# A change to a kernel

A Trainium2 kernel in raw Bass. Each change is traced through the code before it is run; then its result is given, and at the end why.

## The inputs

The reference program's inputs, by name, type and shape:

~~~text
L0_attn_x: float32 [2, 1024, 128]
L0_attn_W_attn: float32 [128, 384]
L0_attn_b_attn: float32 [384]
L0_attn_W_proj: float32 [128, 128]
L0_attn_b_proj: float32 [128]
L0_ffn_Wqkv: float32 [6, 128, 3072]
L0_ffn_q_scale: float32 [6, 64]
L0_ffn_k_scale: float32 [6, 64]
L0_ffn_Wo: float32 [6, 1024, 128]
L0_ffn_ln_g: float32 [6, 128]
L0_ffn_ln_b: float32 [6, 128]
L0_ffn_W1: float32 [6, 128, 682]
L0_ffn_b1: float32 [6, 682]
L0_ffn_W2: float32 [6, 341, 128]
L0_ffn_b2: float32 [6, 128]
~~~

## The kernel

This version passes the check below. Parts that the changes do not touch are left out, as marked.

~~~python
import concourse.bass as bass
from concourse import mybir
from contextlib import ExitStack
B, N, C, P = 2, 1024, 128, 128
TILES = B * N // P
PER_SEQ = N // P
DEPTH, HEADS, WIN = 6, 16, 32
D = 64
DA = C // HEADS
INNER = HEADS * D
FF = int(C * 4 * 2 / 3)
KEYS = WIN + P
FF_CHUNKS = [(0, 128), (128, 128), (256, FF - 256)]
CHUNKS = HEADS // 2
SUPER = 4
SUPERS = TILES // SUPER
HB = 8 * D
PAR = 9
EPS = 1e-5
class Stage:
    def __init__(self, first):
        self.first = first
        self.K = DA if first else D
        self.half = 8 * self.K
    def heads(self, c):
        if self.first:
            return 0, [(2 * c, 2 * c), (2 * c + 1, 2 * c + 1)]
        return 64 * (c % 2), [(g, 2 * g + c % 2) for g in (2 * (c // 2), 2 * (c // 2) + 1)]
    def column(self, head):
        return (head % 8) * self.K
def turn(t, c, opening):
    return t * 10 + (c - (0 if opening else 1) if c < 3 else c if c < 7 else 8)
def out_turn(t, half, closing):
    return t * 10 + (7 if half == 0 else 9 if closing else 12)
QK_AT, V_AT = [0, 1, 2, 4], [3, 5]
PROJECT = {0: 0, 1: 1, 3: 2, 4: 3, 5: 4, 7: 5}
SQUARE = {0: 0, 1: 1, 3: 2, 5: 3}
ROTARY = {1: 0, 2: 1, 4: 2, 6: 3}
VALUES = {4: 0, 7: 1}
LATE = (3, 7)
HEADS_T = {3: 0, 5: 1, 7: 2}
FIRST, LAYER = Stage(True), Stage(False)
def build(nc, x, Wa, ba, Wp, bp, Wqkv, Wo, scales, W1, W2, par, rope, ident, identb, mask, select, out):
    f32, bf16 = mybir.dt.float32, mybir.dt.bfloat16
    ALU, ACT, AX = mybir.AluOpType, mybir.ActivationFunctionType, mybir.AxisListType
    ctx = ExitStack()
    with ctx:
        def sb(name, shape, dt=f32):
            return ctx.enter_context(nc.sbuf_tensor(name, shape, dt))
        def sem(name):
            return ctx.enter_context(nc.semaphore(name))
        x_nat = sb("x_nat", [P, TILES, C])
        y_nat = sb("y_nat", [P, TILES, C])
        ln_nat = sb("ln_nat", [P, TILES, C])
        xA = sb("xA", [C, TILES + 1, P + 1])
        xB = sb("xB", [C, TILES + 1, P + 1])
        wa = sb("wa", [C, 3 * C])
        wp = sb("wp", [C // 2, 2, C])
        bias_a = sb("bias_a", [P, 3 * C])
        bias_p = sb("bias_p", [P, C])
        wqkv = sb("wqkv", [C, 3 * INNER])
        wo = sb("wo", [P, CHUNKS, C])
        w1 = sb("w1", [C, 2 * FF])
        w2 = sb("w2", [P, 3, C])
        vec = sb("vec", [P, PAR])
        scl = sb("scl", [P, 4, D])
        rope0 = sb("rope0", [P, 4, PER_SEQ, D])
        ropeL = sb("ropeL", [P, 4, TILES, D])
        idf = sb("idf", [P, P])
        idb = sb("idb", [P, P], mybir.dt.uint16)
        sel = sb("sel", [P, HEADS])
        shared = sb("shared", [P, 2 * HEADS * KEYS])
        kEach = shared[:, :].rearrange("p (a h k) -> p a h k", a=2, h=HEADS)
        msk = sb("msk", [P, TILES, KEYS], mybir.dt.uint16)
        follows = sb("follows", [P, TILES])
        half_neg = sb("half_neg", [P, TILES])
        xs = sb("xs", [C, 2, P])
        sq = sb("sq", [P, 2, HB])
        n2 = sb("n2", [P, 2, 8])
        n2c = sb("n2c", [P, 2, 8])
        rn = sb("rn", [P, 2, 8])
        tc_ = sb("tc_", [P, 2, HB])
        ts_ = sb("ts_", [P, 2, HB])
        tsum = sb("tsum", [P, 2, HB])
        w_nat = sb("w_nat", [P, 2, HB])
        qT = sb("qT", [P, 2, 8, P])
        kT = sb("kT", [P, 2, 8, KEYS])
        v = sb("v", [P, 2, INNER])
        vprev = sb("vprev", [WIN, 2, INNER])
        nmax = sb("nmax", [P, 2, HEADS])
        prob = sb("prob", [P, 2, 2, KEYS])
        lsum = sb("lsum", [P, 2, HEADS])
        linv = sb("linv", [P, 2, HEADS])
        pT = sb("pT", [P, 2, 2, P])
        pTprev = sb("pTprev", [WIN, 2, 2, WIN])
        o_nat = sb("o_nat", [P, 2, HB])
        oT = sb("oT", [P, 2, HB])
        xf = sb("xf", [C, 2, SUPER, P])
        xn = sb("xn", [P, SUPER, C])
        xnT = sb("xnT", [C, 2, SUPER * P])
        gl = sb("gl", [P, 2, SUPER * P])
        hid = shared[:, 0:2 * 3 * SUPER * P].rearrange("p (a i q) -> p a i q", a=2, i=3)
        stats = sb("stats", [P, TILES, 6])
        mv = sb("mv", [P, TILES, 2])
        veps = sb("veps", [P, TILES])
        rstd = sb("rstd", [P, TILES])
        bank = [ctx.enter_context(nc.psum_tensor(f"bank{i}", [P, 512], f32)) for i in range(8)]
        PJ, SB, PT, OB, TP, YB = bank[0:2], bank[2:4], bank[4], bank[5], bank[6], bank[7]
        phase = sem("phase")
        x_loaded, c_loaded = sem("x_loaded"), sem("c_loaded")
        scl_loaded, qkv_loaded, wo_loaded = sem("scl_loaded"), sem("qkv_loaded"), sem("wo_loaded")
        ffn_loaded = sem("ffn_loaded")
        edge = sem("edge")
        init_done = sem("init_done")
        rope_ready = sem("rope_ready")
        xs_ready = sem("xs_ready")
        pj_ready = sem("pj_ready")
        pj_act = sem("pj_act")
        pj_dve = sem("pj_dve")
        n2_ready = sem("n2_ready")
        pool_step = sem("pool_step")
        w_ready = sem("w_ready")
        tp_full, tp_free = sem("tp_full"), sem("tp_free")
        prev_ready = sem("prev_ready")
        s_ready = sem("s_ready")
        max_ready = sem("max_ready")
        p_ready = sem("p_ready")
        pt_full, pt_free = sem("pt_full"), sem("pt_free")
        pv_done = sem("pv_done")
        linv_ready = sem("linv_ready")
        o_evac = sem("o_evac")
        wo_done = sem("wo_done")
        y_free = sem("y_free")
        a_qkv = sem("a_qkv")
        k_each = sem("k_each")
        a_pj = sem("a_pj")
        ln_step, ln_pow = sem("ln_step"), sem("ln_pow")
        lnT_full, lnT_free = sem("lnT_full"), sem("lnT_free")
        f_x, f_t1, f_st, f_eps, f_pow, f_xn, f_t2, f_xnT = (sem(n) for n in (
            "f_x", "f_t1", "f_st", "f_eps", "f_pow", "f_xn", "f_t2", "f_xnT"))
        f_gate, f_act, f_up, f_hid, f_down, f_out = (sem(n) for n in (
            "f_gate", "f_act", "f_up", "f_hid", "f_down", "f_out"))
        out_ready, out_stored = sem("out_ready"), sem("out_stored")
        CONSTS = 16 * 9
        def at_least(eng, s, value):
            if not (isinstance(value, int) and value <= 0):
                eng.wait_ge(s, value)
        def begin(eng, k):
            at_least(eng, phase, 4 * k)
        def end(eng):
            eng.drain().then_inc(phase, 1)
        T1, T2, GATE, UP, DOWN = bank[0:2], bank[6], bank[2:4], bank[4:6], bank[7]
        def tiles(eng, tile, close, base):
            tile(base, 0, 0, True, False)
            tile(base + 1, 1, 1, False, False)
            with eng.Fori(1, TILES // 2 - 1) as i:
                tile(base + i * 2, i * 2, 0, False, False)
                tile(base + i * 2 + 1, i * 2 + 1, 1, False, False)
            tile(base + TILES - 2, TILES - 2, 0, False, False)
            tile(base + TILES - 1, TILES - 1, 1, False, True)
            close(base + TILES - 1, TILES - 1, 1)
        block = ctx.enter_context(nc.Block())
        @block.sync
        def _(eng):
            for s in range(SUPERS):
                eng.dma_start(x_nat[:, s * SUPER:(s + 1) * SUPER, :],
                              x[s * SUPER * P:(s + 1) * SUPER * P, :].rearrange("(t p) c -> p t c", p=P)
                              ).then_inc(x_loaded, 16)
            for dst, src in ((idf[:, :], ident), (idb[:, :], identb), (wa[:, :], Wa), (wp[:, :, :], Wp.rearrange("(h p) c -> p h c", h=2)),
                             (bias_a[:, :], ba), (bias_p[:, :], bp), (msk[:, :, :], mask),
                             (rope0[:, :, :, :], rope), (sel[:, :], select)):
                eng.dma_start(dst, src).then_inc(c_loaded, 16)
            for l in range(DEPTH):
                if l:
                    eng.wait_ge(rope_ready, 4 * l)
                eng.dma_start(scl[:, :, :], scales[l, :, :, :]).then_inc(scl_loaded, 16)
                if l:
                    eng.wait_ge(pj_ready, 6 * TILES * l)
                eng.dma_start(wqkv[:, :], Wqkv[l, :, :]).then_inc(qkv_loaded, 16)
                if l:
                    eng.wait_ge(wo_done, 2 * TILES * (l + 1))
                eng.dma_start(wo[:, :, :], Wo[l, :, :].rearrange("(i p) c -> p i c", p=P)).then_inc(wo_loaded, 16)
                if l:
                    eng.wait_ge(f_out, SUPERS * l)
                eng.dma_start(w1[:, :], W1[l, :, :]).then_inc(ffn_loaded, 16)
                eng.dma_start(w2[:, :, :], W2[l, :, :].rearrange("(i p) c -> p i c", p=P)).then_inc(ffn_loaded, 16)
                eng.dma_start(vec[:, :], par[l, :, :]).then_inc(ffn_loaded, 16)
            for s in range(SUPERS):
                eng.wait_ge(out_ready, s + 1)
                eng.dma_start(out[s * SUPER * P:(s + 1) * SUPER * P, :].rearrange("(t p) c -> p t c", p=P),
                              x_nat[:, s * SUPER:(s + 1) * SUPER, :]).then_inc(out_stored, 16)
            eng.wait_ge(out_stored, 16 * SUPERS)
        @block.gpsimd
        def _(eng):
            nc.gpsimd.memset(half_neg[:, :], -0.5).then_inc(init_done, 1)
            nc.gpsimd.memset(w_nat[:, :, :], 0.0).then_inc(init_done, 1)
            nc.gpsimd.memset(kT[:, :, :, :], 0.0).then_inc(init_done, 1)
            nc.gpsimd.memset(v[:, :, :], 0.0).then_inc(init_done, 1)
            nc.gpsimd.memset(xA[:, :, :], 0.0).then_inc(init_done, 1)
            nc.gpsimd.memset(xB[:, :, :], 0.0).then_inc(init_done, 1)
            nc.gpsimd.memset(o_nat[:, :, 0:P], 0.0).then_inc(init_done, 1)
            nc.gpsimd.memset(follows[:, :], 1.0).then_inc(init_done, 1)
            eng.wait_ge(init_done, 8)
            nc.gpsimd.memset(follows[:, 0:TILES:PER_SEQ], 0.0).then_inc(init_done, 1)
            eng.wait_ge(init_done, 9)
            def pow_rstd(k):
                eng.wait_ge(ln_step, 2 * k + 1)
                nc.gpsimd.tensor_tensor(rstd[:, :], veps[:, :], half_neg[:, :], ALU.pow).then_inc(ln_pow, 1)
            def rotate(q_idx):
                for j in range(4):
                    r, Q = j % 2, q_idx + j
                    eng.wait_ge(pj_dve, Q + 1)
                    nc.gpsimd.tensor_tensor(tsum[:, r, :], tc_[:, r, :], ts_[:, r, :], ALU.add)
                    nc.gpsimd.tensor_scalar(n2c[:, r, :], n2[:, r, :], 1e-24, None, ALU.max).then_inc(pool_step, 1)
                    eng.wait_ge(pool_step, 2 * Q + 1)
                    nc.gpsimd.tensor_tensor(rn[:, r, :], n2c[:, r, :], half_neg[:, 0:8], ALU.pow).then_inc(pool_step, 1)
                    eng.wait_ge(pool_step, 2 * Q + 2)
                    at_least(eng, tp_free, TILES + Q - 1)
                    nc.gpsimd.tensor_tensor(
                        w_nat[:, r, :].rearrange("p (h d) -> p h d", d=D), tsum[:, r, :].rearrange("p (h d) -> p h d", d=D),
                        rn[:, r, :].rearrange("p (h o) -> p h o", o=1).to_broadcast([P, 8, D]), ALU.mult).then_inc(w_ready, 1)
            pow_rstd(0)
            end(eng)
            begin(eng, 1)
            def split_keys(t, p):
                for c in range(CHUNKS):
                    if c == 0:
                        eng.wait_ge(tp_free, t + 1)
                        eng.wait_ge(prev_ready, t * 2 + 2)
                    nc.gpsimd.tensor_tensor(
                        kEach[:, p, 2 * c:2 * c + 2, :],
                        kT[:, p, 0, :].rearrange("p (o k) -> p o k", o=1).to_broadcast([P, 2, KEYS]),
                        sel[:, 2 * c:2 * c + 2].rearrange("p (h o) -> p h o", o=1).to_broadcast([P, 2, KEYS]),
                        ALU.mult).then_inc(k_each, 1)
            split_keys(0, 0)
            split_keys(1, 1)
            with eng.Fori(1, TILES // 2) as i:
                split_keys(i * 2, 0)
                split_keys(i * 2 + 1, 1)
            end(eng)
            begin(eng, 2)
            pow_rstd(1)
            pow_rstd(2)
            end(eng)
            begin(eng, 3)
            eng.wait_ge(c_loaded, CONSTS)
            with eng.Fori(0, DEPTH) as l:
                eng.wait_ge(scl_loaded, (l + 1) * 16)
                for k in range(4):
                    nc.gpsimd.tensor_tensor(
                        ropeL[:, k, :, :].rearrange("p (b t) d -> p b (t d)", b=B),
                        rope0[:, k, :, :].rearrange("p (o t) d -> p o (t d)", o=1).to_broadcast([P, B, PER_SEQ * D]),
                        ropeS(scl, k, P, B), ALU.mult).then_inc(rope_ready, 1)
                rotate(l * (TILES * 4))
                with eng.Fori(1, TILES) as n:
                    rotate((l * TILES + n) * 4)
                for s in range(SUPERS):
                    F = l * SUPERS + s
                    eng.wait_ge(f_eps, F + 1)
                    nc.gpsimd.tensor_tensor(rstd[:, 0:SUPER], veps[:, 0:SUPER], half_neg[:, 0:SUPER], ALU.pow
                                            ).then_inc(f_pow, 1)
            pow_rstd(3)
        @block.scalar
        def _(eng):
            def lnT(k):
                for s in range(SUPERS):
                    K = k * SUPERS + s
                    eng.wait_ge(lnT_full, K + 1)
                    src = bank[s][:, :].rearrange("p (t q) -> p t q", t=SUPER)
                    tl = slice(s * SUPER, (s + 1) * SUPER)
                    nc.scalar.activation(xA[:, tl, 1:P + 1], src, ACT.Copy)
                    for j in range(SUPER):
                        n = s * SUPER + j + 1
                        if n % PER_SEQ:
                            nc.scalar.activation(xA[:, n, 0:1], src[:, j, P - 1:P], ACT.Copy)
            def copy_input(n, p, shift):
                lo = C // 2
                nc.scalar.activation(xs[0:lo, p, :], xA[0:lo, n, 1:P + 1], ACT.Copy).then_inc(xs_ready, 1)
                a = 0 if shift else 1
                nc.scalar.activation(xs[lo:C, p, :], xA[lo:C, n, a:P + a], ACT.Copy).then_inc(xs_ready, 1)
            def shifted(l, s):
                lo, tl = C // 2, slice(s * SUPER, (s + 1) * SUPER)
                eng.wait_ge(y_free, (l + 1) * TILES + (s + 1) * SUPER)
                if s >= 2:
                    eng.wait_ge(edge, l + 1)
                    eng.wait_ge(f_t1, l * SUPERS + s - 1)
                nc.scalar.activation(xf[0:lo, s % 2, :, :], xB[0:lo, tl, 1:P + 1], ACT.Copy).then_inc(f_x, 1)
                nc.scalar.activation(xf[lo:C, s % 2, :, :], xB[lo:C, tl, 0:P], ACT.Copy).then_inc(f_x, 1)
            def exps(t, p, c, opening):
                st = stage[0]
                G, r = t * 8 + c, c % 2
                eng.wait_ge(max_ready, G + 1)
                at_least(eng, pt_full, (turn(t, c - 2, opening) if c >= 2 else turn(t - 1, c + 6, False)) + 1)
                for h, (g, head) in enumerate(st.heads(c)[1]):
                    last = nc.scalar.activation(
                        prob[:, r, h, :], SB[r][:, h * KEYS:(h + 1) * KEYS], ACT.Exp,
                        bias=nmax[:, p, 2 * c + h:2 * c + h + 1], accum_out=lsum[:, p, head:head + 1])
                last.then_inc(p_ready, 1)
            def square(t, j, fresh=False):
                J, Q = (t - TILES) * 6 + QK_AT[j], (t - TILES) * 4 + j
                eng.wait_ge(pj_ready, J + 1)
                if not (fresh and j < 2):
                    eng.wait_ge(n2_ready, Q - 1)
                nc.scalar.activation(sq[:, j % 2, :], PJ[QK_AT[j] % 2][:, :], ACT.Square).then_inc(pj_act, 1)
            def values(t, p, j):
                J = (t - TILES) * 6 + V_AT[j]
                eng.wait_ge(pj_ready, J + 1)
                eng.wait_ge(pv_done, (t - 1) * 8)
                eng.wait_ge(prev_ready, t * 2)
                nc.scalar.activation(v[:, p, j * HB:(j + 1) * HB], PJ[V_AT[j] % 2][:, :], ACT.Copy).then_inc(pj_act, 1)
            def heads_out_T(t, half, closing):
                eng.wait_ge(pt_full, out_turn(t, half, closing) + 1)
                at_least(eng, wo_done, (t - 1) * 2 + half + 1)
                rows, cols = (C // 2, P) if stage[0].first else (P, HB)
                nc.scalar.activation(oT[0:rows, half, 0:cols], PT[0:rows, 0:cols], ACT.Copy).then_inc(pt_free, 1)
            def heads_T(t, p, j):
                Q = TILES + (t - TILES) * 4 + j
                eng.wait_ge(tp_full, Q + 1)
                eng.wait_ge(s_ready, (t - 1) * 8)
                eng.wait_ge(prev_ready, t * 2)
                src = TP[:, :].rearrange("p (g q) -> p g q", g=4)
                g0 = 4 * (j // 2)
                dst = qT[:, p, g0:g0 + 4, :] if j % 2 == 0 else kT[:, p, g0:g0 + 4, WIN:KEYS]
                nc.scalar.activation(dst, src, ACT.Copy).then_inc(tp_free, 1)
            def heads_T_first(t, p):
                at_least(eng, s_ready, (t - 1) * 8)
                at_least(eng, prev_ready, t * 2)
                eng.wait_ge(tp_full, t + 1)
                nc.scalar.activation(qT[:, p, 0, :], TP[:, 0:P], ACT.Copy, scale=DA ** -0.5)
                nc.scalar.activation(kT[:, p, 0, WIN:KEYS], TP[:, P:2 * P], ACT.Copy).then_inc(tp_free, 1)
            stage = [FIRST]
            eng.wait_ge(init_done, 9)
            lnT(0)
            end(eng)
            begin(eng, 1)
            copy_input(0, 0, False)
            heads_T_first(0, 0)
            exps(0, 0, 0, True)
            def tile_first(t, n, p, opening, closing):
                if not closing:
                    copy_input(n + 1, 1 - p, False)
                for c in range(CHUNKS):
                    if c < CHUNKS - 1:
                        exps(t, p, c + 1, opening)
                    elif not closing:
                        exps(t + 1, 1 - p, 0, False)
                    if c == 2 and not closing:
                        heads_T_first(t + 1, 1 - p)
                    if c == 2 and not opening:
                        heads_out_T(t - 1, 1, False)
                    if c == 6:
                        heads_out_T(t, 0, False)
            tiles(eng, tile_first, lambda t, n, p: heads_out_T(t, 1, True), 0)
            end(eng)
            begin(eng, 2)
            lnT(1)
            end(eng)
            stage[0] = LAYER
            begin(eng, 3)
            with eng.Fori(0, DEPTH) as l:
                t0 = TILES + l * TILES
                copy_input(0, 0, True)
                square(t0, 0, True)
                square(t0, 1, True)
                square(t0, 2, True)
                values(t0, 0, 0)
                heads_T(t0, 0, 0)
                heads_T(t0, 0, 1)
                square(t0, 3, True)
                values(t0, 0, 1)
                exps(t0, 0, 0, True)
                def tile(t, n, p, opening, closing):
                    if not closing:
                        copy_input(n + 1, 1 - p, True)
                    for c in range(CHUNKS):
                        if c < CHUNKS - 1:
                            exps(t, p, c + 1, opening)
                        elif not closing:
                            exps(t + 1, 1 - p, 0, False)
                        if c == 0 and opening:
                            heads_T(t, p, 2)
                        if c == 1:
                            heads_T(t, p, 3)
                        if not closing:
                            if c in SQUARE:
                                square(t + 1, SQUARE[c])
# ... lines 387 to 394 left out
                def close(t, n, p):
                    shifted(l, 0)
                    shifted(l, 1)
                    heads_out_T(t, 1, True)
                tiles(eng, tile, close, t0)
                eng.wait_ge(ffn_loaded, (l + 1) * 48)
                def normed_T(s):
                    F = l * SUPERS + s
                    eng.wait_ge(f_t2, F + 1)
                    if s >= 2:
                        eng.wait_ge(f_up, (F - 1) * 3)
                    nc.scalar.activation(xnT[:, s % 2, :], T2[:, :], ACT.Identity, scale=vec[:, 0:1],
                                         bias=vec[:, 1:2]).then_inc(f_xnT, 1)
                def gate(s, i):
                    m = FF_CHUNKS[i][1]
                    k, r = (l * SUPERS + s) * 3 + i, (s * 3 + i) % 2
                    eng.wait_ge(f_gate, k + 1)
                    if s * 3 + i >= 2:
                        eng.wait_ge(f_hid, k - 1)
                    nc.scalar.activation(gl[0:m, r, :], GATE[r][0:m, :], ACT.Gelu,
                                         bias=vec[0:m, 5 + i:6 + i]).then_inc(f_act, 1)
# ... lines 416 to 433 left out
        def _(eng):
            def norms(src, k, tl=range(TILES)):
# ... lines 436 to 444 left out
                fst[0] += 1
                nc.vector.tensor_scalar(veps[:, :], mv[:, :, 1], EPS, None, ALU.add).then_inc(ln_step, 1)
                eng.wait_ge(ln_pow, k + 1)
                for n in tl:
# ... lines 449 to 451 left out
            fst = [1]
            def maxima(t, p, c):
                G, r = t * 8 + c, c % 2
                eng.wait_ge(s_ready, G + 1)
                if c == 0:
                    at_least(eng, p_ready, (t - 1) * 8)
                nc.vector.tensor_reduce(nmax[:, p, 2 * c:2 * c + 2],
                                        SB[r][:, 0:2 * KEYS].rearrange("p (h k) -> p h k", h=2),
                                        AX.X, ALU.max, negate=True).then_inc(max_ready, 1)
            def probs_T(t, c, opening):
                G, r = t * 8 + c, c % 2
                eng.wait_ge(pt_full, turn(t, c, opening) + 1)
                at_least(eng, pv_done, G - 1)
                nc.vector.tensor_copy(pT[:, r, :, :], PT[:, 0:2 * P].rearrange("p (h q) -> p h q", h=2))
                nc.vector.tensor_copy(pTprev[:, r, :, :],
                                      PT[0:WIN, 2 * P:2 * P + 2 * WIN].rearrange("p (h q) -> p h q", h=2)
                                      ).then_inc(pt_free, 1)
            def heads_out(t, p, half):
                H, w = t * 2 + half, stage[0].K
                eng.wait_ge(pv_done, t * 8 + 4 * half + 4)
                hs = slice(8 * half, 8 * half + 8)
                nc.vector.reciprocal(linv[:, p, hs], lsum[:, p, hs]).then_inc(linv_ready, 1)
                eng.wait_ge(linv_ready, H + 1)
                nc.vector.tensor_tensor(
                    o_nat[:, half, 0:w * 8].rearrange("p (h d) -> p h d", d=w),
                    OB[:, 0:w * 8].rearrange("p (h d) -> p h d", d=w),
                    linv[:, p, hs].rearrange("p (h o) -> p h o", o=1).to_broadcast([P, 8, w]),
                    ALU.mult).then_inc(o_evac, 1)
            def residual(t, n):
                eng.wait_ge(wo_done, t * 2 + 2)
                if stage[0].first:
                    nc.vector.tensor_tensor(y_nat[:, n, :], YB[:, 0:C], bias_p[:, :], ALU.add).then_inc(y_free, 1)
                else:
                    nc.vector.tensor_tensor(xB[:, n + 1, 0:1], YB[:, P - 1:P], xA[:, n, P:P + 1], ALU.add)
                    nc.vector.tensor_tensor(xB[:, n, 1:P + 1], YB[:, 0:P], xA[:, n, 1:P + 1], ALU.add
                                            ).then_inc(y_free, 1)
            def copy_prev(t, n, p):
                at_least(eng, s_ready, (t - 1) * 8)
                at_least(eng, pv_done, (t - 1) * 8)
                nc.vector.tensor_scalar(kT[:, p, :, 0:WIN], kT[:, 1 - p, :, P:KEYS], follows[:, bass.ds(n, 1)], None, ALU.mult).then_inc(prev_ready, 1)
                nc.vector.tensor_copy(vprev[:, p, :], v[P - WIN:P, 1 - p, :]).then_inc(prev_ready, 1)
            def rotary(t, n, j, fresh=False):
                i = t - TILES
                Q, r, pj = i * 4 + j, j % 2, PJ[QK_AT[j] % 2]
                eng.wait_ge(pj_act, i * 6 + QK_AT[j] + 1)
                if not (fresh and j < 2):
                    eng.wait_ge(w_ready, Q - 1)
                heads3 = "p (h d) -> p h d"
                nc.vector.tensor_reduce(n2[:, r, :], sq[:, r, :].rearrange(heads3, d=D), AX.X, ALU.add
                                        ).then_inc(n2_ready, 1)
                k = 2 * (j % 2)
                nc.vector.tensor_tensor(
                    tc_[:, r, :].rearrange(heads3, d=D), pj[:, :].rearrange(heads3, d=D),
                    ropeL[:, k, n, :].rearrange("p (o d) -> p o d", o=1).to_broadcast([P, 8, D]), ALU.mult)
                for a in range(2):
                    lo, hi = a * (D // 2), (1 - a) * (D // 2)
                    last = nc.vector.tensor_tensor(
                        ts_[:, r, :].rearrange(heads3, d=D)[:, :, lo:lo + D // 2],
                        pj[:, :].rearrange(heads3, d=D)[:, :, hi:hi + D // 2],
                        ropeL[:, k + 1, n, lo:lo + D // 2].rearrange("p (o d) -> p o d", o=1
                                                                     ).to_broadcast([P, 8, D // 2]), ALU.mult)
                last.then_inc(pj_dve, 1)
            def qkv_first(t, p):
                eng.wait_ge(a_pj, t + 1)
                at_least(eng, tp_free, t)
                at_least(eng, pv_done, (t - 1) * 8)
                at_least(eng, prev_ready, t * 2)
                nc.vector.tensor_tensor(w_nat[:, 0, 0:2 * C], PJ[0][:, 0:2 * C], bias_a[:, 0:2 * C], ALU.add
                                        ).then_inc(a_qkv, 1)
                nc.vector.tensor_tensor(v[:, p, 0:C], PJ[0][:, 2 * C:3 * C], bias_a[:, 2 * C:3 * C], ALU.add
                                        ).then_inc(a_qkv, 1)
            stage = [FIRST]
            eng.wait_ge(x_loaded, 16 * SUPERS)
            norms(x_nat, 0)
            end(eng)
            begin(eng, 1)
            eng.wait_ge(c_loaded, CONSTS)
            copy_prev(0, 0, 0)
            qkv_first(0, 0)
            maxima(0, 0, 0)
            maxima(0, 0, 1)
            def tile_first(t, n, p, opening, closing):
                for c in range(CHUNKS):
                    if c == 1 and not opening:
                        heads_out(t - 1, 1 - p, 1)
                    if c == 5:
                        heads_out(t, p, 0)
                    if c not in LATE:
                        probs_T(t, c, opening)
                    if c < CHUNKS - 2:
                        maxima(t, p, c + 2)
                    elif not closing:
                        maxima(t + 1, 1 - p, c + 2 - CHUNKS)
                    if c in LATE:
                        probs_T(t, c, opening)
                    if c == 1 and not closing:
                        qkv_first(t + 1, 1 - p)
                    if c == 3 and not closing:
                        eng.wait_ge(tp_free, t + 1)
                        eng.wait_ge(a_qkv, t * 2 + 2)
                        copy_prev(t + 1, n + 1, 1 - p)
                    if c == 4 and not opening:
                        residual(t - 1, n - 1)
            def close(t, n, p):
                heads_out(t, p, 1)
                residual(t, n)
            tiles(eng, tile_first, close, 0)
            end(eng)
            begin(eng, 2)
            norms(y_nat, 1)
            eng.wait_ge(ln_step, 4)
            for n in range(TILES):
                last = nc.vector.tensor_tensor(x_nat[:, n, :], x_nat[:, n, :], ln_nat[:, n, :], ALU.add)
            last.then_inc(f_st, 1)
            eng.wait_ge(f_st, fst[0])
# ... lines 567 to 572 left out
            with eng.Fori(0, DEPTH) as l:
# ... lines 574 to 582 left out
                def tile(t, n, p, opening, closing):
                    for c in range(CHUNKS):
# ... lines 585 to 590 left out
                        if c < CHUNKS - 2:
                            maxima(t, p, c + 2)
                        elif not closing:
                            maxima(t + 1, 1 - p, c + 2 - CHUNKS)
                        if c in LATE:
# ... lines 596 to 604 left out
                def norm_stats(s):
                    F = l * SUPERS + s
                    eng.wait_ge(f_t1, F + 1)
                    for j in range(SUPER):
                        last = nc.vector.bn_stats(stats[:, j, :], T1[s % 2][:, j * C:(j + 1) * C])
                    eng.drain()
                    for j in range(SUPER):
                        last = nc.vector.bn_aggr(mv[:, j, :], stats[:, j, :])
                    last.then_inc(f_st, 1)
                    eng.wait_ge(f_st, F + 1 + base_st)
                    nc.vector.tensor_scalar(veps[:, 0:SUPER], mv[:, 0:SUPER, 1], EPS, None, ALU.add).then_inc(f_eps, 1)
                def norm(s):
                    F = l * SUPERS + s
                    eng.wait_ge(f_pow, F + 1)
                    if s:
                        eng.wait_ge(f_t2, F)
                    for j in range(SUPER):
                        last = nc.vector.tensor_scalar(xn[:, j, :], T1[s % 2][:, j * C:(j + 1) * C], mv[:, j, 0:1],
                                                       rstd[:, j:j + 1], ALU.subtract, ALU.mult)
                    last.then_inc(f_xn, 1)
                def hidden(s, i):
                    m = FF_CHUNKS[i][1]
                    k, r = (l * SUPERS + s) * 3 + i, (s * 3 + i) % 2
                    eng.wait_ge(f_act, k + 1)
                    eng.wait_ge(f_up, k + 1)
                    nc.vector.scalar_tensor_tensor(hid[0:m, s % 2, i, :], UP[r][0:m, :], vec[0:m, 2 + i:3 + i],
                                                   gl[0:m, r, :], ALU.add, ALU.mult).then_inc(f_hid, 1)
                def output(s):
                    eng.wait_ge(f_down, l * SUPERS + s + 1)
                    y4 = DOWN[:, :].rearrange("p (t q) -> p t q", t=SUPER)
                    t4 = slice(s * SUPER, (s + 1) * SUPER)
                    nc.vector.scalar_tensor_tensor(xA[:, s * SUPER + 1:(s + 1) * SUPER + 1, 0:1], y4[:, :, P - 1:P],
                                                   vec[:, 8:9], xB[:, t4, P:P + 1], ALU.add, ALU.add)
                    nc.vector.scalar_tensor_tensor(xA[:, t4, 1:P + 1], y4, vec[:, 8:9], xB[:, t4, 1:P + 1],
                                                   ALU.add, ALU.add).then_inc(f_out, 1)
                def close(t, n, p):
                    eng.wait_ge(y_free, t0 + PER_SEQ)
                    nc.vector.memset(xB[:, PER_SEQ, 0:1], 0.0).then_inc(edge, 1)
                    norm_stats(0)
                    heads_out(t, p, 1)
                    norm(0)
                    norm_stats(1)
                    residual(t, n)
# ... lines 648 to 673 left out
            eng.wait_ge(f_st, at + 2)
            nc.vector.tensor_scalar(veps[:, :], mv[:, :, 1], EPS, None, ALU.add).then_inc(ln_step, 1)
            eng.wait_ge(ln_pow, 4)
            for n in range(TILES):
# ... lines 678 to 681 left out
            for s in range(SUPERS):
                t4 = slice(s * SUPER, (s + 1) * SUPER)
                nc.vector.tensor_tensor(x_nat[:, t4, :], x_nat[:, t4, :], ln_nat[:, t4, :], ALU.add).then_inc(out_ready, 1)
        @block.tensor
        def _(eng):
            def transposes(src, k):
                for s in range(SUPERS):
                    for j in range(SUPER):
                        last = nc.tensor.transpose(bank[s][:, j * P:(j + 1) * P], src(s * SUPER + j), idf[:, :])
                    last.then_inc(lnT_full, 1)
            def scores(t, n, p, c):
                st = stage[0]
                G, r = t * 8 + c, c % 2
                base, pair = st.heads(c)
                if c == 0:
                    eng.wait_ge(tp_free, t + 1 if st.first else TILES + (t - TILES) * 4 + 2)
                    eng.wait_ge(prev_ready, t * 2 + 2)
                if st.first:
                    eng.wait_ge(k_each, t * CHUNKS + c + 1)
                if c == 4 and not st.first:
                    eng.wait_ge(tp_free, TILES + (t - TILES) * 4 + 4)
                at_least(eng, p_ready, G - 1)
                nc.tensor.matmul(SB[r][:, 0:2 * KEYS], idb[:, :].bitcast(bf16),
                                 msk[:, n, :].bitcast(bf16).rearrange("p (o k) -> p o k", o=1).to_broadcast([P, 2, KEYS]),
                                 start=True, stop=False, skip_group_check=True)
                for h, (g, head) in enumerate(pair):
                    lhs, rhs = ((qT[:, p, 0, :], kEach[:, p, g, :]) if st.first else
                                (qT[base:base + D, p, g, :], kT[base:base + D, p, g, :]))
                    last = nc.tensor.matmul(SB[r][:, h * KEYS:(h + 1) * KEYS], lhs, rhs, start=False, stop=True,
                                            skip_group_check=True)
                last.then_inc(s_ready, 1)
            def transpose_probs(t, c, opening):
                G, r = t * 8 + c, c % 2
                eng.wait_ge(p_ready, G + 1)
                at_least(eng, pt_free, turn(t, c, opening))
                for h in range(2):
                    nc.tensor.transpose(PT[:, h * P:(h + 1) * P], prob[:, r, h, WIN:KEYS], idf[:, :])
                for h in range(2):
                    last = nc.tensor.transpose(PT[0:WIN, 2 * P + h * WIN:2 * P + (h + 1) * WIN],
                                               prob[0:WIN, r, h, 0:WIN], idf[0:WIN, 0:WIN])
                last.then_inc(pt_full, 1)
            def weigh_values(t, p, c, opening):
                st = stage[0]
                eng.wait_ge(pt_free, turn(t, c, opening) + 1)
                if c == 0:
                    at_least(eng, o_evac, t * 2)
                    if st.first:
                        eng.wait_ge(a_qkv, t * 2 + 2)
                    else:
                        eng.wait_ge(pj_act, (t - TILES) * 6 + V_AT[0] + 1)
                if c == 4:
                    eng.wait_ge(o_evac, t * 2 + 1)
                    if not st.first:
                        eng.wait_ge(pj_act, (t - TILES) * 6 + V_AT[1] + 1)
                r = c % 2
                for h, (g, head) in enumerate(st.heads(c)[1]):
                    a, vc = st.column(head), slice(head * st.K, (head + 1) * st.K)
                    nc.tensor.matmul(OB[:, a:a + st.K], pT[:, r, h, :], v[:, p, vc], start=True, stop=False,
                                     skip_group_check=True)
                    last = nc.tensor.matmul(OB[0:WIN, a:a + st.K], pTprev[:, r, h, :], vprev[:, p, vc],
                                            start=False, stop=True, skip_group_check=True)
                last.then_inc(pv_done, 1)
            def project(t, p, x, fresh=False):
                i = t - TILES
                if x == 0:
                    eng.wait_ge(xs_ready, t * 2 + 2)
                if not (fresh and x < 2):
                    eng.wait_ge(pj_act, i * 6 + x - 1)
                    if x in (0, 2, 3, 4):
                        eng.wait_ge(pj_dve, i * 4 + {0: 0, 2: 1, 3: 2, 4: 3}[x])
                col = [0, INNER, HB, 2 * INNER, INNER + HB, 2 * INNER + HB][x]
                nc.tensor.matmul(PJ[x % 2][:, :], xs[:, p, :], wqkv[:, col:col + HB], start=True, stop=True
                                 ).then_inc(pj_ready, 1)
            def transpose_heads(t, j):
                Q = (t - TILES) * 4 + j
                eng.wait_ge(w_ready, Q + 1)
                eng.wait_ge(tp_free, TILES + Q)
                for i in range(4):
                    last = nc.tensor.transpose(TP[:, i * P:(i + 1) * P], w_nat[:, j % 2, i * P:(i + 1) * P], idf[:, :])
                last.then_inc(tp_full, 1)
            def project_first(t, p):
                eng.wait_ge(xs_ready, t * 2 + 2)
                at_least(eng, a_qkv, t * 2)
                nc.tensor.matmul(PJ[0][:, 0:3 * C], xs[:, p, :], wa[:, :], start=True, stop=True).then_inc(a_pj, 1)
            def transpose_first(t):
                eng.wait_ge(a_qkv, t * 2 + 1)
                at_least(eng, tp_free, t)
                for i in range(2):
                    last = nc.tensor.transpose(TP[:, i * P:(i + 1) * P], w_nat[:, 0, i * P:(i + 1) * P], idf[:, :])
                last.then_inc(tp_full, 1)
            def transpose_out(t, half, closing):
                eng.wait_ge(o_evac, t * 2 + half + 1)
                eng.wait_ge(pt_free, out_turn(t, half, closing))
                for i in range(1 if stage[0].first else 4):
                    last = nc.tensor.transpose(PT[:, i * P:(i + 1) * P], o_nat[:, half, i * P:(i + 1) * P], idf[:, :])
                last.then_inc(pt_full, 1)
            def project_out(t, half, closing):
                eng.wait_ge(pt_free, out_turn(t, half, closing) + 1)
                if half == 0:
                    at_least(eng, y_free, t)
                if stage[0].first:
                    nc.tensor.matmul(YB[:, 0:C], oT[0:C // 2, half, 0:P], wp[:, half, :], start=half == 0,
                                     stop=half == 1).then_inc(wo_done, 1)
                    return
                for i in range(4):
                    last = nc.tensor.matmul(YB[:, 0:P], wo[:, 4 * half + i, :], oT[:, half, i * P:(i + 1) * P],
                                            start=half == 0 and i == 0, stop=half == 1 and i == 3)
                last.then_inc(wo_done, 1)
            def tile(t, n, p, opening, closing):
                for c in range(CHUNKS):
                    if c not in LATE:
                        transpose_probs(t, c, opening)
                    if c < CHUNKS - 2:
                        scores(t, n, p, c + 2)
                    elif not closing:
                        scores(t + 1, n + 1, 1 - p, c + 2 - CHUNKS)
                    if stage[0].first:
                        if not closing:
                            if c == 0:
                                project_first(t + 1, 1 - p)
                            if c == 2:
                                transpose_first(t + 1)
                    else:
                        if not closing and c in PROJECT:
                            project(t + 1, 1 - p, PROJECT[c])
                    if c:
                        weigh_values(t, p, c - 1, opening)
                    elif not opening:
                        weigh_values(t - 1, 1 - p, CHUNKS - 1, False)
                    if c in LATE:
                        transpose_probs(t, c, opening)
                    if not stage[0].first:
                        if c == 0 and opening:
                            transpose_heads(t, 2)
                        if c == 1:
                            transpose_heads(t, 3)
                        if not closing and c in HEADS_T:
                            transpose_heads(t + 1, HEADS_T[c])
                    if not opening:
                        if c == 2:
                            transpose_out(t - 1, 1, False)
                        if c == 3:
                            project_out(t - 1, 1, False)
                    if c == 6:
                        transpose_out(t, 0, False)
                    if c == 7:
                        project_out(t, 0, False)
            def close(t, n, p):
                weigh_values(t, p, CHUNKS - 1, False)
                transpose_out(t, 1, True)
                project_out(t, 1, True)
            stage = [FIRST]
            eng.wait_ge(c_loaded, CONSTS)
            eng.wait_ge(ln_step, 2)
            transposes(lambda n: ln_nat[:, n, :], 0)
            end(eng)
            begin(eng, 1)
            project_first(0, 0)
            transpose_first(0)
            scores(0, 0, 0, 0)
            scores(0, 0, 0, 1)
            tiles(eng, tile, close, 0)
            end(eng)
            begin(eng, 2)
            eng.wait_ge(ln_step, 6)
            transposes(lambda n: ln_nat[:, n, :], 1)
            end(eng)
            stage[0] = LAYER
            begin(eng, 3)
            with eng.Fori(0, DEPTH) as l:
                eng.wait_ge(qkv_loaded, (l + 1) * 16)
                eng.wait_ge(wo_loaded, (l + 1) * 16)
                t0 = TILES + l * TILES
                project(t0, 0, 0, True)
                project(t0, 0, 1, True)
                project(t0, 0, 2, True)
                project(t0, 0, 3, True)
                transpose_heads(t0, 0)
                transpose_heads(t0, 1)
                scores(t0, 0, 0, 0)
# ... lines 862 to 864 left out
                def transpose_in(s):
                    F = l * SUPERS + s
                    eng.wait_ge(f_x, F * 2 + 2)
                    for j in range(SUPER):
                        last = nc.tensor.transpose(T1[s % 2][:, j * C:(j + 1) * C], xf[:, s % 2, j, :], idf[:, :])
                    last.then_inc(f_t1, 1)
                def transpose_normed(s):
                    eng.wait_ge(f_xn, l * SUPERS + s + 1)
                    for j in range(SUPER):
                        last = nc.tensor.transpose(T2[:, j * P:(j + 1) * P], xn[:, j, :], idf[:, :])
                    last.then_inc(f_t2, 1)
                def gate_up(s, i):
                    a, m = FF_CHUNKS[i]
                    F, r = l * SUPERS + s, (s * 3 + i) % 2
                    if i == 0:
                        eng.wait_ge(f_xnT, F + 1)
                    if s * 3 + i >= 2:
                        eng.wait_ge(f_hid, F * 3 + i - 1)
                    nc.tensor.matmul(GATE[r][0:m, :], w1[:, FF + a:FF + a + m], xnT[:, s % 2, :], start=True, stop=True
                                     ).then_inc(f_gate, 1)
                    nc.tensor.matmul(UP[r][0:m, :], w1[:, a:a + m], xnT[:, s % 2, :], start=True, stop=True
                                     ).then_inc(f_up, 1)
                def down(s):
                    F = l * SUPERS + s
                    eng.wait_ge(f_hid, F * 3 + 3)
                    if s:
                        eng.wait_ge(f_out, F)
                    else:
                        eng.wait_ge(y_free, t0 + TILES)
                    for i, (_, m) in enumerate(FF_CHUNKS):
                        last = nc.tensor.matmul(DOWN[:, :], w2[0:m, i, :], hid[0:m, s % 2, i, :], start=i == 0, stop=i == 2)
                    last.then_inc(f_down, 1)
                def close_layer(t, n, p):
                    transpose_in(0)
                    weigh_values(t, p, CHUNKS - 1, False)
                    transpose_in(1)
                    transpose_out(t, 1, True)
                    transpose_normed(0)
                    project_out(t, 1, True)
# ... lines 904 to 918 left out
def ropeS(scl, k, P, B):
    return scl[:, k, :].rearrange("p (o d) -> p o d", o=1).to_broadcast([P, B * 8, 64])
def _constants():
# ... lines 922 to 925 left out
    t = np.arange(N, dtype=f)
    freqs = t[:, None] * inv_freq[None, :]
    freqs = np.concatenate([freqs, freqs], -1)
    base = (half + f(0.4 * D)) / f(1.4 * D)
    scale = base[None, :] ** ((t - f(N // 2)) / f(WIN // 2))[:, None]
    scale = np.concatenate([scale, scale], -1).astype(f)
    cos, sin = np.cos(freqs), np.sin(freqs)
# ... lines 933 to 935 left out
    rope = tabs.reshape(4, PER_SEQ, P, D).transpose(2, 0, 1, 3).astype(f)
    i = np.arange(P)[:, None]
    j = np.arange(KEYS)[None, :] - WIN
    ok = (j <= i) & (j >= i - WIN)
    tile = np.arange(TILES)[:, None, None] % PER_SEQ
    ok = ok[None] & ((j[None] >= 0) | (tile > 0))
    mask = np.where(ok, 0.0, -1e30).transpose(1, 0, 2).astype(f)
    eye = np.eye(P, dtype=f)
    def bf16_bits(a):
        return (np.ascontiguousarray(a).view(np.uint32) >> 16).astype(np.uint16)
    return np.ascontiguousarray(rope), eye, bf16_bits(eye), bf16_bits(mask)
def kernel(L0_attn_x, L0_attn_W_attn, L0_attn_b_attn, L0_attn_W_proj, L0_attn_b_proj, L0_ffn_Wqkv, L0_ffn_q_scale,
# ... lines 948 to 951 left out
    A = np.ascontiguousarray
    rope, eye, eyeb, mask = _constants()
    def swap(s):
        return np.concatenate([s[:, D // 2:], s[:, :D // 2]], -1)
    qs, ks = np.asarray(L0_ffn_q_scale), np.asarray(L0_ffn_k_scale)
    scales = np.stack([qs, swap(qs), ks, swap(ks)], 1)
    scales = A(np.broadcast_to(scales[:, None], (DEPTH, P, 4, D)))
    par = np.zeros((DEPTH, P, PAR), np.float32)
    b1 = np.asarray(L0_ffn_b1)
# ... lines 961 to 974 left out
    aps = [nc.dram_tensor(k, a.shape, mybir.dt.from_np(a.dtype), kind="ExternalInput").ap() for k, a in ins.items()]
    out = nc.dram_tensor("out", (B * N, C), mybir.dt.float32, kind="ExternalOutput").ap()
# ... lines 977 to 980 left out
~~~

## The check

Each version is built for the chip and then run in the instruction-level simulator with its race detector on. The run must end, and the outputs must be finite and agree with the reference within bounds. A version can fail by a data race, a semaphore race, a deadlock, NaN or inf, wrong values, a read of memory that it has not written, or a refusal by the build. The simulator fills memory that was never written with NaN and refuses most reads of bytes that still belong to an earlier tile. The race detector takes semaphore waits and drains, with what follows from them, as order. Queue order serves between TensorE's matmuls and transposes, except in the row-tile case below; on another engine it does not order a compute instruction's write after an earlier compute instruction's read, whatever the distance. It also counts as data races, when nothing orders them, two engines on one PSUM bank and 32-partition quadrant, reads included; two matmuls from different row tiles of one tiling mode into one bank and quadrant; and two Pool instructions in which different Q7 cores both read or both write the same 16 partitions, the cores being counted from each operand's start partition. A wait on an engine's compute instruction covers its earlier compute instructions. Most reads of SBUF or PSUM bytes last written under another tensor's name are refused, padding included.

## Change 1, to the kernel above

~~~diff
--- before.py
+++ after.py
@@ -74,6 +74,7 @@
         msk = sb("msk", [P, TILES, KEYS], mybir.dt.uint16)
         follows = sb("follows", [P, TILES])
         half_neg = sb("half_neg", [P, TILES])
+        guard = sb("guard", [P, 8])
         xs = sb("xs", [C, 2, P])
         sq = sb("sq", [P, 2, HB])
         n2 = sb("n2", [P, 2, 8])
@@ -200,21 +201,23 @@
             nc.gpsimd.memset(xB[:, :, :], 0.0).then_inc(init_done, 1)
             nc.gpsimd.memset(o_nat[:, :, 0:P], 0.0).then_inc(init_done, 1)
             nc.gpsimd.memset(follows[:, :], 1.0).then_inc(init_done, 1)
-            eng.wait_ge(init_done, 8)
+            nc.gpsimd.memset(guard[:, :], 1e-24).then_inc(init_done, 1)
+            eng.wait_ge(init_done, 9)
             nc.gpsimd.memset(follows[:, 0:TILES:PER_SEQ], 0.0).then_inc(init_done, 1)
-            eng.wait_ge(init_done, 9)
+            eng.wait_ge(init_done, 10)
             def pow_rstd(k):
                 eng.wait_ge(ln_step, 2 * k + 1)
                 nc.gpsimd.tensor_tensor(rstd[:, :], veps[:, :], half_neg[:, :], ALU.pow).then_inc(ln_pow, 1)
             def rotate(q_idx):
                 for j in range(4):
                     r, Q = j % 2, q_idx + j
+                    eng.wait_ge(n2_ready, Q + 1)
+                    nc.gpsimd.tensor_tensor(n2c[:, r, :], n2[:, r, :], guard[:, :], ALU.max).then_inc(pool_step, 1)
+                    eng.wait_ge(pool_step, 3 * Q + 1)
+                    nc.gpsimd.tensor_tensor(rn[:, r, :], n2c[:, r, :], half_neg[:, 0:8], ALU.pow).then_inc(pool_step, 1)
                     eng.wait_ge(pj_dve, Q + 1)
-                    nc.gpsimd.tensor_tensor(tsum[:, r, :], tc_[:, r, :], ts_[:, r, :], ALU.add)
-                    nc.gpsimd.tensor_scalar(n2c[:, r, :], n2[:, r, :], 1e-24, None, ALU.max).then_inc(pool_step, 1)
-                    eng.wait_ge(pool_step, 2 * Q + 1)
-                    nc.gpsimd.tensor_tensor(rn[:, r, :], n2c[:, r, :], half_neg[:, 0:8], ALU.pow).then_inc(pool_step, 1)
-                    eng.wait_ge(pool_step, 2 * Q + 2)
+                    nc.gpsimd.tensor_tensor(tsum[:, r, :], tc_[:, r, :], ts_[:, r, :], ALU.add).then_inc(pool_step, 1)
+                    eng.wait_ge(pool_step, 3 * Q + 3)
                     at_least(eng, tp_free, TILES + Q - 1)
                     nc.gpsimd.tensor_tensor(
                         w_nat[:, r, :].rearrange("p (h d) -> p h d", d=D), tsum[:, r, :].rearrange("p (h d) -> p h d", d=D),
@@ -329,7 +332,7 @@
                 nc.scalar.activation(qT[:, p, 0, :], TP[:, 0:P], ACT.Copy, scale=DA ** -0.5)
                 nc.scalar.activation(kT[:, p, 0, WIN:KEYS], TP[:, P:2 * P], ACT.Copy).then_inc(tp_free, 1)
             stage = [FIRST]
-            eng.wait_ge(init_done, 9)
+            eng.wait_ge(init_done, 10)
             lnT(0)
             end(eng)
             begin(eng, 1)
@@ -791,6 +794,8 @@
                 for c in range(CHUNKS):
                     if c not in LATE:
                         transpose_probs(t, c, opening)
+                    if c in (2, 6):
+                        weigh_values(t, p, c - 1, opening)
                     if c < CHUNKS - 2:
                         scores(t, n, p, c + 2)
                     elif not closing:
@@ -804,7 +809,9 @@
                     else:
                         if not closing and c in PROJECT:
                             project(t + 1, 1 - p, PROJECT[c])
-                    if c:
+                    if c in (2, 6):
+                        pass
+                    elif c:
                         weigh_values(t, p, c - 1, opening)
                     elif not opening:
                         weigh_values(t - 1, 1 - p, CHUNKS - 1, False)
~~~

### Trace

1. The hunks, in order.
 - `guard = sb("guard", [P, 8])`: a new SBUF tensor, 32 bytes per partition.
 - Pool start: a ninth memset, `guard` to 1e-24. The waits on `init_done` become 9 and 10.
 - `rotate`: the max becomes a `tensor_tensor` with `guard`, moved to the front behind `n2_ready >= Q + 1`. The pow comes next, then `pj_dve`, then the `tsum` add, which now increments `pool_step`. The counts go from 2 to 3 per Q. Buffers: `n2`, `n2c`, `rn`, `tsum`, `tc_`, `ts_`, `w_nat`.
 - Scalar: `init_done` wait 9 becomes 10.
 - Tensor `tile`, two hunks: at c = 2 and 6, `weigh_values(t, p, c - 1)` is issued before `scores` instead of after it and, at c = 2 of the first stage, after `transpose_first`. Touches `OB` (bank 5), `pT`, `pTprev`, `v`, `vprev`, `pv_done`.

2. Space. Growth is 32 bytes. The tensors sum to about 204,800 bytes per partition (largest: `shared` 20,480; `ropeL` 16,384; `wqkv` 12,288; `kT` 10,240). The Trainium skill's page on SBUF gives about 208 KiB usable, 212,992 bytes, so roughly 8 KB remain.

3. Init counts. The memsets before the first wait are half_neg, w_nat, kT, v, xA, xB, o_nat, follows, guard: nine. `wait_ge(init_done, 9)` therefore needs all nine, so the second write of `follows` follows the first. That write makes 10, and Pool and Scalar both wait for 10. No other wait on `init_done` is printed. `guard` is written under its own name on all 128 partitions and 8 columns, and Pool has waited for that write long before `rotate` reads it.

4. Operands of the new max. `n2[:, r, :]`, `guard[:, :]` and `n2c[:, r, :]` are all [128, 8] fp32 in SBUF, starting at partition 0. Pool touches no PSUM. Pool already runs `tensor_tensor` with `ALU.pow` on this shape, and max was already used on Pool in the `tensor_scalar`. 1e-24 is a normal fp32 value, so the clamp is numerically the same. Every operand starts at partition 0, so core k meets only its own 16 partitions in each instruction.

5. Is `n2` ready at the earlier read? Vector's `rotary` puts `.then_inc(n2_ready, 1)` on the very `tensor_reduce` that writes `n2[:, r, :]`, one per Q. `n2_ready >= Q + 1` thus means reduce Q has completed. The reduce for Q+2 reuses the slot, and it waits `w_ready >= Q + 1`, i.e. multiply Q, behind which Pool had already waited for max Q.

6. `pool_step` by hand. Q = 0: max gives 1, wait 1; pow gives 2 and add gives 3, wait 3. Q = 1: max 4, wait 4; pow 5, add 6, wait 6. Middle, Q = 100: starts at 300, max 301, wait 301, then wait 303. Last, Q = 383: wait 1150, then 1152. Could the wait for 3Q + 1 be met by another increment? All 3Q earlier increments were waited for by the preceding wait, and only the max is outstanding. Could 3Q + 3 pass with pow or add missing? It needs both in either completion order. The final value 1152 is near `pt_full`'s own scale of ten per tile over 112 tiles, so the size is nothing new.

7. Write after read on Pool, which queue order does not settle.
 - `n2c[r]`: max Q overwrites what pow Q-2 read. Pool waited for 3(Q-2) + 3, which includes that pow.
 - `rn[r]`: pow Q overwrites what multiply Q-2 read. It is now no longer behind `pj_dve`. Is there another chain? The max waited `n2_ready >= Q + 1`; reduce Q is issued after Vector's `wait_ge(w_ready, Q - 1)`, which is multiply Q-2. The chain holds.
 - `tsum[r]`: add Q waits `pj_dve >= Q + 1`, from Vector after the same `w_ready` wait.

8. The `fresh` case skips the `w_ready` wait for j < 2. At layer 1, Q = 64, the slot was last read by multiply 62. That multiply raised `w_ready`, which PE's `transpose_heads(t, 2)` awaited; `tp_full`, then `heads_T`, then `tp_free >= TILES + (t - TILES) * 4 + 4` lead to `scores` at c = 4, and Vector's `maxima` waited for its `s_ready` in the previous layer. Multiply 63 is covered by the same `tp_free` count. Vector's later reduce 64 carries that order to Pool. At layer 0 there is no earlier reader.

9. The multiply reads `tsum` and `rn` after `pool_step >= 3 * Q + 3`, so both producers are done. `tc_` and `ts_` are rewritten for Q+2 after `w_ready >= Q + 1`, which lies behind the awaited add. A hang through the earlier `n2_ready` wait? Vector raises it before `pj_dve` of the same Q, and the reduce needs nothing further from Pool than before.

10. PE hunks: can the earlier `weigh_values` block? At c = 2 it waits `pt_free >= turn(t, 1) + 1`. The preceding `transpose_probs(t, 2)` waits `turn(t, 2)`. Opening t = 0: 2 and 2. Middle t = 5: 51 and 51. At c = 6: `turn(t, 5) + 1` = 10t + 6, and `turn(t, 6)` = 10t + 6. Neither chunk index is 0 or 4, so no `o_evac`, `a_qkv` or `pj_act` wait is involved. The moved call adds no blocking point, in the closing tile included.

11. The order of the weights among themselves stays 0, 1, 2, ..., 7, because the other values of c still issue theirs in place. `OB` sees the same sequence of start and accumulate matmuls. The intervening `scores` and `transpose_first` write banks 2 and 6. Chunk 1 and 5 writes still follow chunk 0 and 4, whose `o_evac` waits guard Vector's reads of `OB`.

12. Does someone lean on `pv_done` to cover the PE work that now comes after it? Only counts 8t + 2 and 8t + 6 move. Their printed waiters are `probs_T` at c = 3 and c = 7 (`G - 1`), which need `pT[1]` and `pTprev[1]` free, and that is exactly weigh 1 or 5. `heads_out` uses 8t + 4 and 8t + 8, and `values`, `qkv_first` and `copy_prev` use whole tiles. `maxima` has its own `s_ready`, `residual` has `wo_done`, and `split_keys` reaches `s_ready` through `prev_ready`. Conversely, `s_ready` now covers one weigh more, which only strengthens it.

13. The reverse risk: does a moved weigh read anything early? `pT[1]` is written by `probs_T(t, 1)` before its `pt_free`, already awaited in step 10. `v` and `vprev` were gated at chunks 0 and 4 (for the first half, and for the second half's V columns).

14. Some of `tile` on Scalar and Vector is left out, so the exact placement of `rotary` there cannot be read; the waits traced lie inside printed helpers. Weighing: no fault was met. The riskiest access is pow Q's write of `rn[r]`, now ahead of `pj_dve`; `eng.wait_ge(w_ready, Q - 1)` before the reduce that raises `n2_ready` closes it. The forecast is a pass.

Verdict before the run: it passes the check (chance of passing: 95 in 100).

### Result

The version was refused by the build.

~~~text
AssertionError: tensor_tensor on nc.gpsimd: max with in0 dt.float32, in1 dt.float32 and out dt.float32 has no Pool-engine datapath: with a floating-point out the Pool engine runs only pow, or add, subtract and mult on floating-point inputs (neuron-cc: NCC_IBIR766 "the Pool engine only supports pow/add/subtract/mult for float TensorTensor", or NCC_IXCG966 / NCC_IXCG083 when in0 is a 32- or 64-bit integer); use nc.vector.tensor_tensor
  line 984, in kernel: build(nc, *aps, out)
  line 194, in build: @block.gpsimd
  line 257, in _: rotate(l * (TILES * 4))
  line 215, in rotate: nc.gpsimd.tensor_tensor(n2c[:, r, :], n2[:, r, :], guard[:, :], ALU.max).then_inc(pool_step, 1)
~~~

## Trying a fix

The build refuses line 215, reached through `rotate(l * (TILES * 4))`: `tensor_tensor` on `nc.gpsimd` with `ALU.max`, where in0, in1 and out are all float32. By the message, with a floating-point out the Pool engine runs only pow, or add, subtract and mult on floating-point inputs. The change set this off by turning the clamp from `tensor_scalar(..., 1e-24, None, ALU.max)` into a `tensor_tensor` against `guard`. Neither the earlier pow of the same shape nor the old scalar max licensed that form. A repair that stays on Pool and keeps the change must supply the clamp in a form Pool accepts, at its new early place. The scalar form did build on Pool. Moving it to Vector, as the message suggests, would alter more ordering. The other printed Pool `tensor_tensor` calls use only pow, add and mult.

~~~diff
--- before.py
+++ after.py
@@ -213,5 +213,5 @@
                     r, Q = j % 2, q_idx + j
                     eng.wait_ge(n2_ready, Q + 1)
-                    nc.gpsimd.tensor_tensor(n2c[:, r, :], n2[:, r, :], guard[:, :], ALU.max).then_inc(pool_step, 1)
+                    nc.gpsimd.tensor_scalar(n2c[:, r, :], n2[:, r, :], 1e-24, None, ALU.max).then_inc(pool_step, 1)
                     eng.wait_ge(pool_step, 3 * Q + 1)
                     nc.gpsimd.tensor_tensor(rn[:, r, :], n2c[:, r, :], half_neg[:, 0:8], ALU.pow).then_inc(pool_step, 1)
~~~

The patched line is the instruction form that the passing kernel already built, with the same bytes and increment, so the refusal should go and the counts of 3 per Q stay. `guard` remains written but unread, with its ninth `init_done` increment intact. The risk is a second fault hidden by the build: the early write of `rn[r]`, or the moved `weigh_values`. The first is ordered through `w_ready` and `n2_ready`, the second through `pt_free`, so a pass is likely. Chance of passing: 93 in 100.

The patched version passed the check.

The run confirms that the patch cures the fault: the build accepts the scalar clamp at its early place, and the check passes with both `weigh_values` hunks in, though the patched version was not run on a chip. It gives up only the two-tensor form. `guard` and its memset stay as dead weight, and could go if the `init_done` waits returned to 8 and 9. No run tested any hunk alone.

## Why change 1 failed

The rule that decides the case is the build's, stated in its message: a Pool `tensor_tensor` with a floating-point output takes only pow, or add, subtract and mult on floating-point inputs. Before the change the maximum was a `tensor_scalar` with the immediate 1e-24, a different instruction, which the build accepts. The refusal comes while `rotate` is being emitted, so no semaphore or order of events plays a part.

On a chip. The build refuses this version, so no program exists and nothing reaches a chip.

The trace in hindsight. Step 4 went wrong. It argued "Pool already runs `tensor_tensor` with `ALU.pow` on this shape, and max was already used on Pool in the `tensor_scalar`". From those two facts it took the untried pair, `tensor_tensor` with max, to be legal. It checked memory, shape and partitions but never the operation for this instruction on this engine.

The printed code offered a warning: every other printed Pool `tensor_tensor` uses pow, add or mult, and the only printed Pool max stood in a `tensor_scalar` with an immediate. The patched version returns to that form and keeps the early place and the count of three per Q.

Step 6's "`pt_full`'s own scale" comparison is loose: that count reaches 1120, below 1152. This does not affect the verdict.

To carry over. When a change adds a Pool `tensor_tensor`, or gives one another ALU operation or dtype, check the pair of instruction and ALU operation for that engine and dtype: with a floating-point output, Pool's `tensor_tensor` takes only pow, or add, subtract and mult on floating-point inputs.
